# A change to a kernel

A Trainium2 kernel in raw Bass. Each change is traced through the code before it is run; then its result is given, and at the end why.

## The inputs

From the reference program:

~~~python
kernel_name = 'mk_vit_tower_d1_tok_img768_r4_87a2d4'
~~~

The reference program's inputs, by name, type and shape:

~~~text
x: float32 [16, 3, 96, 96]
L0_tok_proj_w: float32 [192, 768]
L0_tok_proj_b: float32 [192]
L0_tok_cls_token: float32 [1, 1, 192]
L0_tok_pos_embedding: float32 [1, 37, 192]
L0_attn_W_qkv: float32 [192, 576]
L0_attn_W_proj: float32 [192, 192]
L0_attn_b_proj: float32 [192]
L0_attn_gamma: float32 [192]
L0_attn_beta: float32 [192]
L0_attn_random_features: float32 [64, 16]
L0_ffn_router_w: float32 [8, 192]
L0_ffn_w1: float32 [8, 192, 768]
L0_ffn_w2: float32 [8, 768, 192]
~~~

## The kernel

This version passes the check below.

~~~python
from contextlib import ExitStack
import numpy as np
import concourse.bass as bass
from concourse import mybir
from concourse.alu_op_type import AluOpType as ALU
ACT = mybir.ActivationFunctionType
AX = mybir.AxisListType
F32 = mybir.dt.float32
F32R = mybir.dt.float32r
B, C, IMG, PATCH = 16, 3, 96, 16
NP = (IMG // PATCH) ** 2
N = NP + 1
TOK = B * N
HALF = TOK // 2
D = 192
DR = D - 128
KC = PATCH * PATCH * C // 128
T = -(-TOK // 128)
TP = 128 * T
LAST = TOK - 128 * (T - 1)
H, DH, M = 12, 16, 64
PAIRS = H // 2
HG = 4
NG = H // HG
IT = 3
S = -(-B // IT)
VW = DH + 1
E, F = 8, 768
FC = F // 128
WB = 2 * 128 + D
LN_EPS = 1e-5
DEN_EPS = 1e-6
A_QK, A_V, A_RF, A_MASK = 0, NG * 128, NG * 128 + D, NG * 128 + D + HG * M
A_END = A_MASK + 4
B_P, B_R, B_GAM, B_BET, B_TRI = 0, D, D + E, 2 * D + E, 3 * D + E
B_END = B_TRI + E * E
R_QK, R_V, R_P, R_R = 0, NG * 128, NG * 128 + D, NG * 128 + 2 * D
R_END = R_R + E
def vit_tower(nc, xT, embed_w, pos_w, ident_w, att_a, att_b, att_r, expert_w, out):
    ctx = ExitStack()
    with ctx:
        def sb(name, shape, dt=F32):
            return ctx.enter_context(nc.sbuf_tensor(name, shape, dt))
        def psum(name, shape):
            return ctx.enter_context(nc.psum_tensor(name, shape, F32))
        def sem(name):
            return ctx.enter_context(nc.semaphore(name))
        tokP = psum("tokP", [128, 2, 512])
        turnP = psum("turnP", [128, 2, 512])
        featP = psum("featP", [128, 2, 2, 512])
        ident = sb("ident", [128, 128])
        wa = sb("wa", [128, A_END])
        wb = sb("wb", [128, B_END])
        wr = sb("wr", [DR + 1, R_END])
        h = sb("h", [128, T, D])
        hb = sb("hb", [128, T, D])
        xn1 = sb("xn1", [128, T, D])
        xTa = sb("xTa", [128, TP])
        xTb = sb("xTb", [DR, TP])
        nmr = sb("nmr", [128, T])
        stat = sb("stat", [128, 3, T, 6])
        mv = sb("mv", [128, 3, T, 2])
        ve = sb("ve", [128, 3, T])
        rstd = sb("rstd", [128, 3, T])
        mhalf = sb("mhalf", [128, 1])
        den = sb("den", [128, 4, 2 * H])
        rden = sb("rden", [128, 4, 2 * H])
        oTa = sb("oTa", [128, TP])
        oTb = sb("oTb", [DR + 1, TP])
        res = sb("res", [128, T, D])
        xn2 = sb("xn2", [128, T, 256])
        lmax = sb("lmax", [128, T])
        lg = sb("lg", [128, T, E])
        pe_ = sb("pexp", [128, T, E])
        psumr = sb("psumr", [128, T])
        prec = sb("prec", [128, T])
        prob = sb("prob", [128, T, E])
        beats = sb("beats", [128, T, E, E])
        ties = sb("ties", [128, T, E, E])
        rank = sb("rank", [128, T, E])
        gate = sb("gate", [128, T, E])
        x2 = sb("x2", [128, 2, TP])
        x2h = sb("x2h", [128, 2, TP], F32R)
        x2l = sb("x2l", [128, TP], F32R)
        w_raw = sb("w_raw", [128, 2, FC, WB])
        whl = sb("whl", [128, 2, FC, 2, WB], F32R)
        wh, wl = whl[:, :, :, 0, :], whl[:, :, :, 1, :]
        attention = ExitStack()
        def early_sb(name, shape):
            return attention.enter_context(nc.sbuf_tensor(name, shape, F32))
        with ExitStack() as embedding:
            x_sb = embedding.enter_context(nc.sbuf_tensor("x_sb", [128, T, KC * 128], F32))
            embed_sb = embedding.enter_context(nc.sbuf_tensor("embed_sb", [128, KC, D], F32))
            pos_sb = embedding.enter_context(nc.sbuf_tensor("pos_sb", [N + 2, D + TP], F32))
        qp = early_sb("qp", [128, PAIRS, TOK])
        qa = early_sb("qa", [128, NG, TOK])
        ka = early_sb("ka", [128, NG, TOK])
        kp = early_sb("kp", [IT * N, 2, H * M])
        vm = early_sb("vm", [IT * N, 2, IT, H, VW])
        kv = early_sb("kv", [128, B, PAIRS, 2 * VW])
        o = early_sb("o", [128, 4, 2 * H, DH])
        attention.close()
        act_full = sb("act_full", [128, 2, TOK])
        res_low = sb("res_low", [128, T, D])
        hh = sb("hh", [128, 2, FC, TOK], F32R)
        hl = sb("hl", [128, 2, FC, TOK], F32R)
        x_landed = [sem(f"x_landed{t}") for t in range(T)]
        embed_landed = sem("embed_landed")
        pos_landed = sem("pos_landed")
        ident_landed = sem("ident_landed")
        wa_landed = sem("wa_landed")
        wb_landed = sem("wb_landed")
        wr_landed = sem("wr_landed")
        w_landed = [sem(f"w_landed{u}") for u in range(2)]
        w_high = sem("w_high")
        w_split = sem("w_split")
        x2_high = sem("x2_high")
        x2_split = sem("x2_split")
        hid_split = sem("hid_split")
        out_stored = sem("out_stored")
        pool_const = sem("pool_const")
        embed_done = sem("embed_done")
        h_ready = sem("h_ready")
        ve_ready = [sem(f"ve_ready{n}") for n in range(3)]
        rstd_ready = [sem(f"rstd_ready{n}") for n in range(3)]
        hb_ready = sem("hb_ready")
        xn_ready = sem("xn_ready")
        turned = sem("turned")
        xT_ready = sem("xT_ready")
        x2_ready = sem("x2_ready")
        qk_done = sem("qk_done")
        q_copied = sem("q_copied")
        k_copied = sem("k_copied")
        q_ready = sem("q_ready")
        k_ready = sem("k_ready")
        v_done = sem("v_done")
        vm_ready = sem("vm_ready")
        kproj_done = sem("kproj_done")
        qproj_done = sem("qproj_done")
        kp_ready = sem("kp_ready")
        qp_ready = sem("qp_ready")
        kv_done = sem("kv_done")
        kv_low = sem("kv_low")
        kv_high = sem("kv_high")
        att_done = sem("att_done")
        bank_cleared = sem("bank_cleared")
        nmr_ready = sem("nmr_ready")
        xn2_ready = sem("xn2_ready")
        y_done = sem("y_done")
        o_ready = sem("o_ready")
        o_turned = sem("o_turned")
        oT_ready = sem("oT_ready")
        router_done = sem("router_done")
        lg_ready = sem("lg_ready")
        pexp_ready = sem("pexp_ready")
        up_done = sem("up_done")
        hid_ready = sem("hid_ready")
        down_done = sem("down_done")
        summed = sem("summed")
        res_ready = sem("res_ready")
        dve_step = sem("dve_step")
        def y_tile(t):
            return featP[:, t // 2, t % 2, 0:D] if t < 4 else tokP[:, 1, 0:D]
        block = ctx.enter_context(nc.Block())
        @block.sync
        def _(sp):
            sp.dma_start(embed_sb[:].rearrange("p c d -> p (c d)"), embed_w).then_inc(embed_landed, 16)
            sp.dma_start(x_sb[:, 0, :], xT[0]).then_inc(x_landed[0], 16)
            sp.dma_start(pos_sb[:], pos_w).then_inc(pos_landed, 16)
            sp.dma_start(x_sb[:, 1, :], xT[1]).then_inc(x_landed[1], 16)
            sp.dma_start(ident[:], ident_w).then_inc(ident_landed, 16)
            sp.dma_start(x_sb[:, 2, :], xT[2]).then_inc(x_landed[2], 16)
            sp.dma_start(x_sb[:, 3, :], xT[3]).then_inc(x_landed[3], 16)
            sp.dma_start(wr[:], att_r).then_inc(wr_landed, 16)
            sp.dma_start(x_sb[:, 4, :], xT[4]).then_inc(x_landed[4], 16)
            sp.dma_start(wa[:], att_a).then_inc(wa_landed, 16)
            sp.dma_start(wb[:], att_b).then_inc(wb_landed, 16)
            for k in range(2):
                sp.dma_start(w_raw[:, k].rearrange("p c w -> p (c w)"), expert_w[k]).then_inc(w_landed[k], 16)
            def load(k, u):
                sp.wait_ge(w_split, (k - 1) * FC)
                src = expert_w[k] if isinstance(k, int) else expert_w[bass.ds(k, 1)].rearrange("k p w -> (k p) w")
                sp.dma_start(w_raw[:, u].rearrange("p c w -> p (c w)"), src).then_inc(w_landed[u], 16)
            with sp.Fori(1, E // 2) as i:
                load(i * 2, 0)
                load(i * 2 + 1, 1)
            load(E, 0)
            for t in range(T):
                n = 128 if t < T - 1 else LAST
                sp.wait_ge(res_ready, t + 1)
                sp.dma_start(out[128 * t:128 * t + n, :], res[0:n, t, :]).then_inc(out_stored, 16)
            sp.wait_ge(out_stored, 16 * T)
        @block.gpsimd
        def _(pool):
            nc.gpsimd.memset(mhalf[:], -0.5).then_inc(pool_const, 1)
            nc.gpsimd.memset(kv[:], 0.0).then_inc(pool_const, 1)
            nc.gpsimd.memset(oTa[:, TOK:TP], 0.0).then_inc(pool_const, 1)
            nc.gpsimd.memset(oTb[0:DR, TOK:TP], 0.0).then_inc(pool_const, 1)
            pool.wait_ge(pool_const, 4)
            nc.gpsimd.memset(oTb[DR:DR + 1, :], 1.0).then_inc(pool_const, 1)
            pool.wait_ge(pool_const, 5)
            def inverse_root(norm, t):
                pool.wait_ge(ve_ready[norm], t + 1)
                nc.gpsimd.tensor_tensor(rstd[:, norm, t:t + 1], ve[:, norm, t:t + 1], mhalf[:], ALU.pow).then_inc(rstd_ready[norm], 1)
            for t in range(T):
                inverse_root(0, t)
            pool.wait_ge(wb_landed, 16)
            for t in range(T):
                nc.gpsimd.tensor_tensor(hb[:, t, :], h[:, t, :], wb[:, B_BET:B_BET + D], ALU.add).then_inc(hb_ready, 1)
            for t in range(T + 1):
                if t < T:
                    inverse_root(1, t)
                if t >= 1:
                    inverse_root(2, t - 1)
        @block.scalar
        def _(act):
            for t in range(T + 1):
                if t < T:
                    act.wait_ge(embed_done, t + 1)
                    nc.scalar.copy(h[:, t, :], tokP[:, t % 2, 0:D]).then_inc(h_ready, 1)
                if t >= 1:
                    act.wait_ge(turned, t)
                    c = slice(128 * (t - 1), 128 * t)
                    nc.scalar.copy(xTa[:, c], turnP[:, (t - 1) % 2, 0:128]).then_inc(xT_ready, 1)
                    nc.scalar.copy(xTb[:, c], turnP[0:DR, (t - 1) % 2, 128:256]).then_inc(xT_ready, 1)
            for i in range(2 * NG):
                n, g = i // NG, i % NG
                c = slice(HALF * n, HALF * (n + 1))
                act.wait_ge(qk_done, i + 1)
                nc.scalar.copy(ka[0:64, g, c], featP[64:128, (i // 2) % 2, i % 2, 0:HALF]).then_inc(k_copied, 1)
                act.wait_ge(k_copied, i + 1)
                nc.scalar.activation(ka[64:128, g, c], ka[0:64, g, c], ACT.Square).then_inc(k_ready, 1)
            def kv_rows_high(s):
                n = min(IT, B - IT * s)
                act.wait_ge(kv_done, s + 1)
                nc.scalar.activation(
                    kv[64:128, IT * s:IT * s + n, :, VW:2 * VW].rearrange("p i h v -> p h i v"),
                    turnP[64:128].rearrange("p b (h c) -> p (b h) c", c=128)[:, 0:PAIRS, 0:2 * VW * n].rearrange("p h (i v) -> p h i v", i=n)[:, :, :, VW:2 * VW],
                    ACT.Copy, scale=1.0 / M).then_inc(kv_high, 1)
            def high(k, u, j, cols=slice(0, WB)):
                nc.scalar.copy(wh[:, u, j, cols], w_raw[:, u, j, cols]).then_inc(w_high, 1)
            act.wait_ge(pool_const, 5)
            act.wait_ge(w_landed[0], 16)
            act.wait_ge(w_landed[1], 16)
            for s in range(S):
                rows = min(IT, B - IT * s) * N
                act.wait_ge(kproj_done, s + 1)
                if s >= 2:
                    act.wait_ge(kv_done, s - 1)
                nc.scalar.activation(kp[0:rows, s % 2, :], featP[0:rows, 0].rearrange("p b c -> p (b c)")[:, 0:H * M], ACT.Exp).then_inc(kp_ready, 1)
                act.wait_ge(qproj_done, s + 1)
                nc.scalar.activation(qp[:, s, :].rearrange("p (n t) -> p n t", n=2), featP[:, 1, :, 0:HALF], ACT.Exp).then_inc(qp_ready, 1)
                if s >= 1:
                    kv_rows_high(s - 1)
                high(0, 0, s, slice(0, 256))
            kv_rows_high(S - 1)
            def take_oT(k):
                act.wait_ge(o_turned, k + 1)
                c = slice(4 * N * k, 4 * N * (k + 1))
                for dst, at, rows in ((oTa, 0, 128), (oTb, 256, DR)):
                    nc.scalar.copy(dst[0:rows, c].rearrange("p (i n) -> p i n", n=N),
                                   turnP[0:rows, k % 2, at:at + 256].rearrange("p (i n) -> p i n", n=64)[:, :, 0:N]).then_inc(oT_ready, 1)
            for j in range(FC):
                high(1, 1, j)
            for k in range(4):
                take_oT(k)
            for t in range(T + 1):
                if t < T:
                    act.wait_ge(nmr_ready, t + 1)
                    nc.scalar.activation(xn2[:, t, 0:D], res[:, t, :], ACT.Identity, bias=nmr[:, t:t + 1],
                                         scale=rstd[:, 2, t:t + 1]).then_inc(xn2_ready, 1)
                    nc.scalar.activation(xn2[:, t, D:256], res[:, t, 128:D], ACT.Identity, bias=nmr[:, t:t + 1],
                                         scale=rstd[:, 2, t:t + 1]).then_inc(xn2_ready, 1)
                if t >= 1:
                    act.wait_ge(turned, T + t)
                    c = slice(128 * (t - 1), 128 * t)
                    src = turnP[:, (t - 1) % 2, 0:256].rearrange("p (h n) -> p h n", h=2)
                    nc.scalar.copy(x2h[:, :, c], src).then_inc(x2_high, 1)
                    nc.scalar.copy(x2[:, :, c], src).then_inc(x2_ready, 1)
            act.wait_ge(lg_ready, 1)
            nc.scalar.activation(pe_[:], lg[:], ACT.Exp).then_inc(pexp_ready, 1)
            def gelu(e, u, j, first=False):
                act.wait_ge(up_done, e * FC + j + 1)
                src = featP[:, j % 2, :, 0:HALF]
                nc.scalar.activation(hh[:, u, j, 0:TOK].rearrange("p (n t) -> p n t", n=2), src, ACT.Gelu_apprx_tanh)
                if not (first and j < 2):
                    act.wait_ge(hid_split, e * FC + j - 1)
                nc.scalar.activation(act_full[:, j % 2, :].rearrange("p (n t) -> p n t", n=2), src,
                                     ACT.Gelu_apprx_tanh).then_inc(hid_ready, 1)
            def stage(e, u, first=False):
                act.wait_ge(w_landed[u], (e - u) * 8 + 32)
                act.wait_ge(up_done if first else down_done, FC if first else e * T)
                for j in range(FC):
                    high(e + 2, u, j)
                    gelu(e + 1, 1 - u, j)
            for j in range(FC):
                gelu(0, 0, j, True)
            stage(0, 0, True)
            with act.Fori(1, E // 2) as i:
                stage(i * 2 - 1, 1)
                stage(i * 2, 0)
        @block.tensor
        def _(pe):
            def turn(t):
                pe.wait_ge(xn_ready, t + 1)
                if t >= 2:
                    pe.wait_ge(xT_ready, 2 * (t - 1))
                pe.transpose(turnP[:, t % 2, 0:128], xn1[:, t, 0:128], ident[:])
                pe.transpose(turnP[0:DR, t % 2, 128:256], xn1[:, t, 128:D], ident[:]).then_inc(turned, 1)
            pe.wait_ge(embed_landed, 16)
            for t in range(T):
                if t < T:
                    pe.wait_ge(x_landed[t], 16)
                    if t >= 2:
                        pe.wait_ge(h_ready, t - 1)
                    for c in range(KC):
                        pe.matmul(tokP[:, t % 2, 0:D], x_sb[:, t, 128 * c:128 * (c + 1)], embed_sb[:, c, :], start=(c == 0), stop=False)
                    if t == 0:
                        pe.wait_ge(pos_landed, 16)
                    pe.matmul(tokP[:, t % 2, 0:D], pos_sb[:, D + 128 * t:D + 128 * (t + 1)], pos_sb[:, 0:D], start=False, stop=True).then_inc(embed_done, 1)
                if t == 2:
                    pe.wait_ge(ident_landed, 16)
                if t >= 2:
                    turn(t - 2)
            pe.wait_ge(wa_landed, 16)
            pe.wait_ge(wr_landed, 16)
            for i in range(2 * NG):
                n, g = i // NG, i % NG
                if i in (1, 2):
                    turn(T - 3 + i)
                pe.wait_ge(xT_ready, 2 * (3 if n == 0 else T))
                if i >= 4:
                    pe.wait_ge(q_copied, i - 3)
                    pe.wait_ge(k_copied, i - 3)
                c = slice(HALF * n, HALF * (n + 1))
                bank = featP[:, (i // 2) % 2, i % 2, 0:HALF]
                pe.matmul(bank, wa[:, A_QK + 128 * g:A_QK + 128 * (g + 1)], xTa[:, c], start=True, stop=False)
                pe.matmul(bank, wr[0:DR, R_QK + 128 * g:R_QK + 128 * (g + 1)], xTb[:, c], start=False, stop=True).then_inc(qk_done, 1)
            def key_sums(s):
                n = min(IT, B - IT * s)
                pe.wait_ge(kp_ready, s + 1)
                pe.wait_ge(vm_ready, s + 1)
                if s >= 1:
                    pe.wait_ge(kv_low, s)
                    pe.wait_ge(kv_high, s)
                for p in range(PAIRS):
                    mm = pe.matmul(turnP[:, p // 4, 128 * (p % 4):128 * (p % 4) + 2 * VW * n].rearrange("p (i v) -> p i v", i=n),
                                   kp[0:n * N, s % 2, 128 * p:128 * (p + 1)],
                                   vm[0:n * N, s % 2, 0:n, 2 * p:2 * p + 2, :].rearrange("p i h v -> p i (h v)"), start=True, stop=True)
                mm.then_inc(kv_done, 1)
            def values(s):
                rows = min(IT, B - IT * s) * N
                c = slice(IT * N * s, IT * N * s + rows)
                if s >= 2:
                    pe.wait_ge(vm_ready, s - 1)
                pe.matmul(tokP[0:rows, s % 2, 0:D], xTa[:, c], wa[:, A_V:A_V + D], start=True, stop=False)
                pe.matmul(tokP[0:rows, s % 2, 0:D], xTb[:, c], wr[0:DR, R_V:R_V + D], start=False, stop=True).then_inc(v_done, 1)
            values(0)
            values(1)
            for s in range(S):
                rows = min(IT, B - IT * s) * N
                c = slice(IT * N * s, IT * N * s + rows)
                if s == 0:
                    pe.wait_ge(k_ready, 2 * NG)
                    pe.wait_ge(q_ready, 2 * NG)
                else:
                    pe.wait_ge(kp_ready, s)
                for g in range(NG):
                    mm = pe.matmul(featP[0:rows, 0, g // 2, 256 * (g % 2):256 * (g % 2) + HG * M], ka[:, g, c], wa[:, A_RF:A_RF + HG * M], start=True, stop=True)
                mm.then_inc(kproj_done, 1)
                if s >= 1:
                    pe.wait_ge(qp_ready, s)
                for n in range(2):
                    mm = pe.matmul(featP[:, 1, n, 0:HALF], wa[:, A_RF + 128 * (s % 2):A_RF + 128 * (s % 2 + 1)],
                                   qa[:, s // 2, HALF * n:HALF * (n + 1)], start=True, stop=True)
                mm.then_inc(qproj_done, 1)
                if s >= 1:
                    key_sums(s - 1)
                if s + 2 < S:
                    values(s + 2)
            key_sums(S - 1)
            pe.wait_ge(qp_ready, S)
            pe.wait_ge(kv_low, S)
            pe.wait_ge(kv_high, S)
            pe.wait_ge(bank_cleared, 1)
            def turn_o(k):
                pe.wait_ge(o_ready, k + 1)
                if k >= 2:
                    pe.wait_ge(oT_ready, 2 * (k - 1))
                for gg in range(2):
                    f = o[:, k, H * gg:H * (gg + 1), :].rearrange("p h d -> p (h d)")
                    pe.transpose(turnP[:, k % 2, 128 * gg:128 * (gg + 1)], f[:, 0:128], ident[:])
                    mm = pe.transpose(turnP[0:DR, k % 2, 256 + 128 * gg:256 + 128 * (gg + 1)], f[:, 128:D], ident[:])
                mm.then_inc(o_turned, 1)
            for k in range(4):
                for gg in range(2):
                    for half in range(2):
                        b = 4 * k + 2 * gg + half
                        for p in range(PAIRS):
                            at = 2 * VW * (PAIRS * gg + p)
                            mm = pe.matmul(featP[64 * half:64 * half + N, k // 2, k % 2, at:at + 2 * VW],
                                           qp[:, p, N * b:N * (b + 1)], kv[:, b, p, :], start=True, stop=True)
                mm.then_inc(att_done, 1)
                if k >= 1:
                    turn_o(k - 1)
            turn_o(3)
            pe.wait_ge(wb_landed, 16)
            for t in range(T):
                pe.wait_ge(oT_ready, 2 * (-(-min(128 * (t + 1), TOK) // (4 * N))))
                c = slice(128 * t, 128 * (t + 1))
                y = y_tile(t)
                pe.matmul(y, ident[:], xn1[:, t, :], start=True, stop=False)
                pe.matmul(y, oTa[:, c], wb[:, B_P:B_P + D], start=False, stop=False)
                pe.matmul(y, oTb[:, c], wr[:, R_P:R_P + D], start=False, stop=True).then_inc(y_done, 1)
            for t in range(T + 1):
                if t < T:
                    pe.wait_ge(xn2_ready, 2 * (t + 1))
                    if t >= 2:
                        pe.wait_ge(x2_ready, t - 1)
                    pe.transpose(turnP[:, t % 2, 0:128], xn2[:, t, 0:128], ident[:])
                    pe.transpose(turnP[:, t % 2, 128:256], xn2[:, t, 128:256], ident[:]).then_inc(turned, 1)
                if t >= 1:
                    pe.wait_ge(x2_ready, t)
                    c = slice(128 * (t - 1), 128 * t)
                    logits = tokP[:, 0, E * (t - 1):E * t]
                    pe.matmul(logits, x2[:, 0, c], wb[:, B_R:B_R + E], start=True, stop=False)
                    pe.matmul(logits, x2[0:DR, 1, c], wr[0:DR, R_R:R_R + E], start=False, stop=True).then_inc(router_done, 1)
            def up(e, u, j, first=False):
                pe.wait_ge(w_split, e * FC + j + 1)
                if not (first and j < 2):
                    pe.wait_ge(hid_ready, e * FC + j - 1)
                a, b = slice(0, 128), slice(128, 256)
                terms = [(wh[:, u, j, a], x2h[:, 0]), (wh[:, u, j, a], x2l[:]), (wl[:, u, j, a], x2h[:, 0]),
                         (wh[:, u, j, b], x2h[:, 1]),
                         (wl[0:DR, u, j, b], x2h[0:DR, 1])]
                for k, (weights, x) in enumerate(terms):
                    for n in range(2):
                        mm = pe.matmul(featP[:, j % 2, n, 0:HALF], weights, x[:, HALF * n:HALF * (n + 1)],
                                       start=(k == 0), stop=(k == len(terms) - 1))
                mm.then_inc(up_done, 1)
            def down(e, u, t, first=False):
                if t == 0:
                    pe.wait_ge(w_split, e * FC + 2 * FC)
                    pe.wait_ge(hid_split, e * FC + FC)
                bank = (u * T + t) % 2
                if first and t < 2:
                    if t == 0:
                        pe.wait_ge(lg_ready, 1)
                else:
                    pe.wait_ge(summed, e * T + t - 1)
                n = 128 if t < T - 1 else LAST
                c = slice(128 * t, 128 * t + n)
                w = slice(256, WB)
                for j in range(FC):
                    pe.matmul(tokP[0:n, bank, 0:2 * D].rearrange("p (k d) -> p k d", k=2), hh[:, u, j, c], whl[:, 1 - u, j, :, w],
                              start=(j == 0), stop=(j == FC - 1), skip_group_check=True)
                    mm = pe.matmul(tokP[0:n, bank, 0:D], hl[:, u, j, c], wh[:, 1 - u, j, w], start=False, stop=(j == FC - 1), skip_group_check=True)
                mm.then_inc(down_done, 1)
            def stage(e, u, first=False):
                for j in range(FC):
                    up(e + 1, 1 - u, j)
                    if j >= 1:
                        down(e, u, j - 1, first)
            pe.wait_ge(x2_split, T)
            for j in range(FC):
                up(0, 0, j, True)
            stage(0, 0, True)
            with pe.Fori(1, E // 2) as i:
                stage(i * 2 - 1, 1)
                stage(i * 2, 0)
            for t in range(T):
                down(E - 1, 1, t)
        @block.vector
        def _(dve):
            steps = [0]
            def mark(ins):
                steps[0] += 1
                ins.then_inc(dve_step, 1)
                return steps[0]
            def link(ins):
                dve.wait_ge(dve_step, mark(ins))
            def moments(norm, t, src):
                link(nc.vector.bn_stats(stat[:, norm, t, :], src))
                link(nc.vector.bn_aggr(mv[:, norm, t, :], stat[:, norm, t, :]))
                add_eps(norm, t)
            def add_eps(norm, t):
                nc.vector.tensor_scalar(ve[:, norm, t:t + 1], mv[:, norm, t, 1:2], LN_EPS, None, ALU.add).then_inc(ve_ready[norm], 1)
            def normalise(norm, t, src, dst):
                dve.wait_ge(rstd_ready[norm], t + 1)
                nc.vector.tensor_scalar(dst[:, t, :], src[:, t, :], mv[:, norm, t, 0:1], rstd[:, norm, t:t + 1],
                                        ALU.subtract, ALU.mult).then_inc(xn_ready, 1)
            nc.vector.memset(featP[:, :, :, HALF:2 * H * VW], 0.0).then_inc(bank_cleared, 1)
            for t in range(T + 1):
                if t < T:
                    dve.wait_ge(h_ready, t + 1)
                    moments(0, t, h[:, t, :])
                if t >= 1:
                    normalise(0, t - 1, h, xn1)
            dve.wait_ge(wa_landed, 16)
            for u in range(2):
                nc.vector.tensor_copy(vm[:, u, :, :, DH:VW].rearrange("p i h v -> p i (h v)"),
                                      wa[0:IT * N, A_MASK:A_MASK + IT].unsqueeze(2).broadcast_to([IT * N, IT, H]))
            for i in range(2 * NG):
                n, g = i // NG, i % NG
                c = slice(HALF * n, HALF * (n + 1))
                dve.wait_ge(qk_done, i + 1)
                nc.vector.tensor_copy(qa[0:64, g, c], featP[0:64, (i // 2) % 2, i % 2, 0:HALF]).then_inc(q_copied, 1)
                dve.wait_ge(q_copied, i + 1)
                nc.vector.tensor_tensor(qa[64:128, g, c], qa[0:64, g, c], qa[0:64, g, c], ALU.mult).then_inc(q_ready, 1)
            def mask_values(s):
                n = min(IT, B - IT * s)
                rows = n * N
                dve.wait_ge(v_done, s + 1)
                if s >= 2:
                    dve.wait_ge(kv_done, s - 1)
                nc.vector.tensor_tensor(
                    vm[0:rows, s % 2, 0:n, :, 0:DH],
                    tokP[0:rows, s % 2, 0:D].rearrange("p (h d) -> p h d", d=DH).unsqueeze(1).broadcast_to([rows, n, H, DH]),
                    wa[0:rows, A_MASK:A_MASK + n].unsqueeze(2).unsqueeze(3).broadcast_to([rows, n, H, DH]),
                    ALU.mult).then_inc(vm_ready, 1)
            def kv_rows_low(s):
                n = min(IT, B - IT * s)
                dve.wait_ge(kv_done, s + 1)
                nc.vector.tensor_scalar(
                    kv[0:64, IT * s:IT * s + n, :, 0:VW].rearrange("p i h v -> p h i v"),
                    turnP[0:64].rearrange("p b (h c) -> p (b h) c", c=128)[:, 0:PAIRS, 0:2 * VW * n].rearrange("p h (i v) -> p h i v", i=n)[:, :, :, 0:VW],
                    1.0 / M, None, ALU.mult).then_inc(kv_low, 1)
            def low(k, u, j, cols=slice(0, WB)):
                dve.wait_ge(w_high, k * FC + j + 1)
                nc.vector.tensor_tensor(wl[:, u, j, cols], w_raw[:, u, j, cols], wh[:, u, j, cols].bitcast(F32), ALU.subtract).then_inc(w_split, 1)
            dve.wait_ge(pool_const, 5)
            for s in range(S):
                mask_values(s)
                if s >= 1:
                    kv_rows_low(s - 1)
                    low(0, 0, s - 1, slice(0, 256))
            kv_rows_low(S - 1)
            low(0, 0, S - 1, slice(0, 256))
            for k in range(4):
                dve.wait_ge(att_done, k + 1)
                both = featP[:, k // 2, k % 2, 0:2 * H * VW].rearrange("p (h v) -> p h v", v=VW)
                link(nc.vector.tensor_scalar(den[:, k, :].unsqueeze(2), both[:, :, DH:VW], DEN_EPS, None, ALU.add))
                link(nc.vector.reciprocal(rden[:, k, :], den[:, k, :]))
                nc.vector.tensor_tensor(o[:, k], both[:, :, 0:DH], rden[:, k, :].unsqueeze(2).broadcast_to([128, 2 * H, DH]),
                                        ALU.mult).then_inc(o_ready, 1)
                low(1, 1, k)
            dve.wait_ge(wb_landed, 16)
            dve.wait_ge(hb_ready, T)
            def x2_low(t):
                c = slice(128 * t, 128 * (t + 1))
                dve.wait_ge(x2_ready, t + 1)
                nc.vector.tensor_tensor(x2l[:, c], x2[:, 0, c], x2h[:, 0, c].bitcast(F32), ALU.subtract)
                nc.vector.tensor_tensor(x2h[64:128, 1, c], x2[64:128, 1, c], x2h[64:128, 1, c].bitcast(F32), ALU.subtract).then_inc(x2_split, 1)
            mark_of = {}
            def need(*what):
                dve.wait_ge(dve_step, mark_of[what])
            for t in range(T + 2):
                a, b, c = t, t - 1, t - 2
                if a < T:
                    dve.wait_ge(y_done, a + 1)
                    mark_of["stats1", a] = mark(nc.vector.bn_stats(stat[:, 1, a, :], y_tile(a)))
                if 0 <= b < T:
                    dve.wait_ge(rstd_ready[1], b + 1)
                    mark_of["affine", b] = mark(nc.vector.scalar_tensor_tensor(
                        out=res[:, b, :], in0=y_tile(b), scalar=mv[:, 1, b, 0:1], in1=wb[:, B_GAM:B_GAM + D], op0=ALU.subtract, op1=ALU.mult))
                if a < T:
                    need("stats1", a)
                    mark_of["mean1", a] = mark(nc.vector.bn_aggr(mv[:, 1, a, :], stat[:, 1, a, :]))
                if 0 <= b < T:
                    need("affine", b)
                    mark_of["residual", b] = mark(nc.vector.scalar_tensor_tensor(
                        out=res[:, b, :], in0=res[:, b, :], scalar=rstd[:, 1, b:b + 1], in1=hb[:, b, :], op0=ALU.mult, op1=ALU.add))
                if a < T:
                    need("mean1", a)
                    add_eps(1, a)
                if 0 <= c < T:
                    dve.wait_ge(rstd_ready[2], c + 1)
                    nc.vector.scalar_tensor_tensor(out=nmr[:, c:c + 1], in0=mv[:, 2, c, 0:1], scalar=-1.0, in1=rstd[:, 2, c:c + 1],
                                                   op0=ALU.mult, op1=ALU.mult).then_inc(nmr_ready, 1)
                if 0 <= b < T:
                    need("residual", b)
                    mark_of["stats2", b] = mark(nc.vector.bn_stats(stat[:, 2, b, :], res[:, b, :]))
                if 0 <= b < T:
                    need("stats2", b)
                    mark_of["mean2", b] = mark(nc.vector.bn_aggr(mv[:, 2, b, :], stat[:, 2, b, :]))
                    need("mean2", b)
                    add_eps(2, b)
            for j in (4, 5):
                low(1, 1, j)
            for t in range(T):
                x2_low(t)
            def hidden_low(e, u, j):
                dve.wait_ge(hid_ready, e * FC + j + 1)
                nc.vector.tensor_tensor(hl[:, u, j, 0:TOK], act_full[:, j % 2, :], hh[:, u, j, 0:TOK].bitcast(F32), ALU.subtract).then_inc(hid_split, 1)
            dve.wait_ge(router_done, T)
            logits = tokP[:, 0, 0:T * E].rearrange("p (t e) -> p t e", e=E)
            link(nc.vector.tensor_reduce(lmax[:].unsqueeze(2), logits, AX.X, ALU.max))
            nc.vector.tensor_tensor(lg[:], logits, lmax[:].unsqueeze(2).broadcast_to([128, T, E]), ALU.subtract).then_inc(lg_ready, 1)
            hidden_low(0, 0, 0)
            dve.wait_ge(pexp_ready, 1)
            link(nc.vector.tensor_reduce(psumr[:].unsqueeze(2), pe_[:], AX.X, ALU.add))
            link(nc.vector.reciprocal(prec[:], psumr[:]))
            link(nc.vector.tensor_tensor(prob[:], pe_[:], prec[:].unsqueeze(2).broadcast_to([128, T, E]), ALU.mult))
            hidden_low(0, 0, 1)
            other = prob[:].unsqueeze(2).broadcast_to([128, T, E, E])
            own = prob[:].unsqueeze(3).broadcast_to([128, T, E, E])
            nc.vector.tensor_tensor(beats[:], other, own, ALU.is_gt)
            link(nc.vector.tensor_tensor(ties[:], other, own, ALU.is_equal))
            hidden_low(0, 0, 2)
            earlier = wb[:, B_TRI:B_TRI + E * E].rearrange("p (a b) -> p a b", b=E).unsqueeze(1).broadcast_to([128, T, E, E])
            link(nc.vector.tensor_tensor(ties[:], ties[:], earlier, ALU.mult))
            hidden_low(0, 0, 3)
            link(nc.vector.tensor_tensor(beats[:], beats[:], ties[:], ALU.add))
            hidden_low(0, 0, 4)
            link(nc.vector.tensor_reduce(rank[:].unsqueeze(3), beats[:], AX.X, ALU.add))
            link(nc.vector.scalar_tensor_tensor(out=gate[:], in0=rank[:], scalar=2.0, in1=prob[:], op0=ALU.is_lt, op1=ALU.mult))
            hidden_low(0, 0, 5)
            def add_expert(e, u, t, first=False):
                bank = (u * T + t) % 2
                dve.wait_ge(down_done, e * T + t + 1)
                n = 128 if t < T - 1 else LAST
                g = gate[0:n, t, e:e + 1] if isinstance(e, int) else gate[0:n, t, bass.ds(e, 1)]
                total, total_low = res[0:n, t, :], res_low[0:n, t, :]
                nc.vector.scalar_tensor_tensor(out=total, in0=tokP[0:n, bank, 0:D], scalar=g, in1=total, op0=ALU.mult, op1=ALU.add)
                if first:
                    last = nc.vector.tensor_scalar(total_low, tokP[0:n, bank, D:2 * D], g, None, ALU.mult)
                else:
                    last = nc.vector.scalar_tensor_tensor(out=total_low, in0=tokP[0:n, bank, D:2 * D], scalar=g, in1=total_low,
                                                          op0=ALU.mult, op1=ALU.add)
                last.then_inc(summed, 1)
            def stage(e, u, first=False):
                for j in range(FC):
                    low(e + 2, u, j)
                    hidden_low(e + 1, 1 - u, j)
                    if j >= 1:
                        if j == 1 and not first:
                            dve.wait_ge(summed, e * T)
                        add_expert(e, u, j - 1, first)
            stage(0, 0, True)
            with dve.Fori(1, E // 2) as i:
                stage(i * 2 - 1, 1)
                stage(i * 2, 0)
            dve.wait_ge(summed, (E - 1) * T)
            for t in range(T):
                add_expert(E - 1, 1, t)
                dve.wait_ge(summed, (E - 1) * T + t + 1)
                n = 128 if t < T - 1 else LAST
                nc.vector.tensor_tensor(res[0:n, t, :], res[0:n, t, :], res_low[0:n, t, :], ALU.add).then_inc(res_ready, 1)
def kernel(x, L0_tok_proj_w, L0_tok_proj_b, L0_tok_cls_token, L0_tok_pos_embedding, L0_attn_W_qkv, L0_attn_W_proj,
           L0_attn_b_proj, L0_attn_gamma, L0_attn_beta, L0_attn_random_features, L0_ffn_router_w, L0_ffn_w1, L0_ffn_w2):
    import concourse.bacc as bacc
    from concourse.bass_utils import run_bass_kernel_spmd
    f32 = np.float32
    def rows(a, n):
        return np.concatenate([a, np.zeros((n - a.shape[0], a.shape[1]), f32)])
    hp = IMG // PATCH
    patches = np.asarray(x).reshape(B, C, hp, PATCH, hp, PATCH).transpose(1, 3, 5, 0, 2, 4).reshape(KC * 128, B, NP)
    xT = np.zeros((KC * 128, TP), f32)
    xT[:, :TOK].reshape(KC * 128, B, N)[:, :, 1:] = patches
    xT = xT.reshape(KC, 128, T, 128).transpose(2, 1, 0, 3).reshape(T, 128, KC * 128)
    embed_w = np.asarray(L0_tok_proj_w).T.reshape(KC, 128, D).transpose(1, 0, 2).reshape(128, KC * D)
    token = np.arange(TP)
    pick = np.zeros((N + 2, TP), f32)
    pick[token[:TOK] % N, token[:TOK]] = 1
    pick[N, :TOK] = token[:TOK] % N == 0
    pick[N + 1, :TOK] = token[:TOK] % N != 0
    pos_w = np.concatenate([np.concatenate([np.asarray(L0_tok_pos_embedding)[0], np.asarray(L0_tok_cls_token)[0],
                                            np.asarray(L0_tok_proj_b)[None]]), pick], axis=1)
    w = np.asarray(L0_attn_W_qkv)
    g = HG * DH
    w_qk = np.concatenate([w[:, D * part + g * i:D * part + g * (i + 1)] for i in range(NG) for part in (0, 1)], axis=1)
    w_v = w[:, 2 * D:]
    rf = np.zeros((128, HG * M), f32)
    for i in range(HG):
        rf[DH * i:DH * (i + 1), M * i:M * (i + 1)] = np.asarray(L0_attn_random_features).T
        rf[64 + DH * i:64 + DH * (i + 1), M * i:M * (i + 1)] = -0.5
    image = np.zeros((128, 4), f32)
    image[np.arange(IT * N), np.arange(IT * N) // N] = 1
    w_p = np.asarray(L0_attn_W_proj)
    w_r = np.asarray(L0_ffn_router_w).T
    wide = [np.broadcast_to(np.asarray(a).reshape(1, -1), (128, a.size))
            for a in (L0_attn_gamma, L0_attn_beta, np.tril(np.ones((E, E), f32), -1))]
    att_a = np.concatenate([w_qk[:128], w_v[:128], rf, image], axis=1)
    att_b = np.concatenate([w_p[:128], w_r[:128], *wide], axis=1)
    att_r = np.concatenate([rows(w_qk[128:], DR + 1), rows(w_v[128:], DR + 1),
                            np.concatenate([w_p[128:], np.asarray(L0_attn_b_proj)[None]]), rows(w_r[128:], DR + 1)], axis=1)
    w1 = np.asarray(L0_ffn_w1).reshape(E, D, FC, 128)
    w2 = np.asarray(L0_ffn_w2).reshape(E, FC, 128, D).transpose(0, 2, 1, 3)
    expert_w = np.zeros((E + 1, 128, FC, WB), f32)
    expert_w[:E, :, :, 0:128] = w1[:, :128]
    expert_w[:E, :DR, :, 128:256] = w1[:, 128:]
    expert_w[:E, DR:, :, 128:256] = w1[:, 128:]
    expert_w[1:, :, :, 256:] = w2
    expert_w = expert_w.reshape(E + 1, 128, FC * WB)
    nc = bacc.Bacc("TRN2", target_bir_lowering=False, num_devices=1)
    arrays, args = {}, []
    for name, a in (("xT", xT), ("embed_w", embed_w), ("pos_w", pos_w), ("ident_w", np.eye(128, dtype=f32)), ("att_a", att_a),
                    ("att_b", att_b), ("att_r", att_r), ("expert_w", expert_w)):
        arrays[name] = np.ascontiguousarray(a)
        args.append(nc.dram_tensor(name, a.shape, F32, kind="ExternalInput").ap())
    args.append(nc.dram_tensor("out", (TOK, D), F32, kind="ExternalOutput").ap())
    vit_tower(nc, *args)
    r = run_bass_kernel_spmd(nc, [arrays], core_ids=[0])
    return r.results[0]["out"].reshape(B, N, D)
~~~

## The check

Each version is built for the chip and then run in the instruction-level simulator with its race detector on. The run must end, and the outputs must be finite and agree with the reference within bounds. A version can fail by a data race, a semaphore race, a deadlock, NaN or inf, wrong values, a read of memory that it has not written, or a refusal by the build. The simulator fills memory that was never written with NaN and refuses most reads of bytes that still belong to an earlier tile.

## Change 1, to the kernel above

~~~diff
--- before.py
+++ after.py
@@ -105,7 +105,8 @@
         hh = sb("hh", [128, 2, FC, TOK], F32R)
         hl = sb("hl", [128, 2, FC, TOK], F32R)
         x_landed = [sem(f"x_landed{t}") for t in range(T)]
-        embed_landed = sem("embed_landed")
+        embed_landed = [sem(f"embed_landed{n}") for n in range(2)]
+        first_landed = [sem(f"first_landed{n}") for n in range(2)]
         pos_landed = sem("pos_landed")
         ident_landed = sem("ident_landed")
         wa_landed = sem("wa_landed")
@@ -164,8 +165,11 @@
         block = ctx.enter_context(nc.Block())
         @block.sync
         def _(sp):
-            sp.dma_start(embed_sb[:].rearrange("p c d -> p (c d)"), embed_w).then_inc(embed_landed, 16)
-            sp.dma_start(x_sb[:, 0, :], xT[0]).then_inc(x_landed[0], 16)
+            for half in range(2):
+                c, w = KC * 128 // 2, KC * D // 2
+                sp.dma_start(embed_sb[:].rearrange("p c d -> p (c d)")[:, w * half:w * (half + 1)],
+                             embed_w[:, w * half:w * (half + 1)]).then_inc(embed_landed[half], 16)
+                sp.dma_start(x_sb[:, 0, c * half:c * (half + 1)], xT[0][:, c * half:c * (half + 1)]).then_inc(first_landed[half], 16)
             sp.dma_start(pos_sb[:], pos_w).then_inc(pos_landed, 16)
             sp.dma_start(x_sb[:, 1, :], xT[1]).then_inc(x_landed[1], 16)
             sp.dma_start(ident[:], ident_w).then_inc(ident_landed, 16)
@@ -181,6 +185,7 @@
                 sp.wait_ge(w_split, (k - 1) * FC)
                 src = expert_w[k] if isinstance(k, int) else expert_w[bass.ds(k, 1)].rearrange("k p w -> (k p) w")
                 sp.dma_start(w_raw[:, u].rearrange("p c w -> p (c w)"), src).then_inc(w_landed[u], 16)
+            sp.wait_ge(w_split, 2 * FC)
             with sp.Fori(1, E // 2) as i:
                 load(i * 2, 0)
                 load(i * 2 + 1, 1)
@@ -253,6 +258,7 @@
                 if s >= 1:
                     kv_rows_high(s - 1)
                 high(0, 0, s, slice(0, 256))
+                high(1, 1, s)
             kv_rows_high(S - 1)
             def take_oT(k):
                 act.wait_ge(o_turned, k + 1)
@@ -260,8 +266,6 @@
                 for dst, at, rows in ((oTa, 0, 128), (oTb, 256, DR)):
                     nc.scalar.copy(dst[0:rows, c].rearrange("p (i n) -> p i n", n=N),
                                    turnP[0:rows, k % 2, at:at + 256].rearrange("p (i n) -> p i n", n=64)[:, :, 0:N]).then_inc(oT_ready, 1)
-            for j in range(FC):
-                high(1, 1, j)
             for k in range(4):
                 take_oT(k)
             for t in range(T + 1):
@@ -307,13 +311,16 @@
                     pe.wait_ge(xT_ready, 2 * (t - 1))
                 pe.transpose(turnP[:, t % 2, 0:128], xn1[:, t, 0:128], ident[:])
                 pe.transpose(turnP[0:DR, t % 2, 128:256], xn1[:, t, 128:D], ident[:]).then_inc(turned, 1)
-            pe.wait_ge(embed_landed, 16)
             for t in range(T):
                 if t < T:
-                    pe.wait_ge(x_landed[t], 16)
+                    if t > 0:
+                        pe.wait_ge(x_landed[t], 16)
                     if t >= 2:
                         pe.wait_ge(h_ready, t - 1)
                     for c in range(KC):
+                        if t == 0 and c % (KC // 2) == 0:
+                            pe.wait_ge(embed_landed[c // (KC // 2)], 16)
+                            pe.wait_ge(first_landed[c // (KC // 2)], 16)
                         pe.matmul(tokP[:, t % 2, 0:D], x_sb[:, t, 128 * c:128 * (c + 1)], embed_sb[:, c, :], start=(c == 0), stop=False)
                     if t == 0:
                         pe.wait_ge(pos_landed, 16)
@@ -383,6 +390,23 @@
             pe.wait_ge(kv_low, S)
             pe.wait_ge(kv_high, S)
             pe.wait_ge(bank_cleared, 1)
+            def router(t):
+                pe.wait_ge(x2_ready, t + 1)
+                c = slice(128 * t, 128 * (t + 1))
+                logits = tokP[:, 0, E * t:E * (t + 1)]
+                pe.matmul(logits, x2[:, 0, c], wb[:, B_R:B_R + E], start=True, stop=False)
+                pe.matmul(logits, x2[0:DR, 1, c], wr[0:DR, R_R:R_R + E], start=False, stop=True).then_inc(router_done, 1)
+            def project(t):
+                if t == 0:
+                    pe.wait_ge(wb_landed, 16)
+                if t == T - 1:
+                    pe.wait_ge(vm_ready, S)
+                pe.wait_ge(oT_ready, 2 * (-(-min(128 * (t + 1), TOK) // (4 * N))))
+                c = slice(128 * t, 128 * (t + 1))
+                y = y_tile(t)
+                pe.matmul(y, ident[:], xn1[:, t, :], start=True, stop=False)
+                pe.matmul(y, oTa[:, c], wb[:, B_P:B_P + D], start=False, stop=False)
+                pe.matmul(y, oTb[:, c], wr[:, R_P:R_P + D], start=False, stop=True).then_inc(y_done, 1)
             def turn_o(k):
                 pe.wait_ge(o_ready, k + 1)
                 if k >= 2:
@@ -403,16 +427,12 @@
                 mm.then_inc(att_done, 1)
                 if k >= 1:
                     turn_o(k - 1)
+                if k >= 2:
+                    project(k - 2)
             turn_o(3)
-            pe.wait_ge(wb_landed, 16)
+            for t in range(2, T):
+                project(t)
             for t in range(T):
-                pe.wait_ge(oT_ready, 2 * (-(-min(128 * (t + 1), TOK) // (4 * N))))
-                c = slice(128 * t, 128 * (t + 1))
-                y = y_tile(t)
-                pe.matmul(y, ident[:], xn1[:, t, :], start=True, stop=False)
-                pe.matmul(y, oTa[:, c], wb[:, B_P:B_P + D], start=False, stop=False)
-                pe.matmul(y, oTb[:, c], wr[:, R_P:R_P + D], start=False, stop=True).then_inc(y_done, 1)
-            for t in range(T + 1):
                 if t < T:
                     pe.wait_ge(xn2_ready, 2 * (t + 1))
                     if t >= 2:
@@ -420,13 +440,9 @@
                     pe.transpose(turnP[:, t % 2, 0:128], xn2[:, t, 0:128], ident[:])
                     pe.transpose(turnP[:, t % 2, 128:256], xn2[:, t, 128:256], ident[:]).then_inc(turned, 1)
                 if t >= 1:
-                    pe.wait_ge(x2_ready, t)
-                    c = slice(128 * (t - 1), 128 * t)
-                    logits = tokP[:, 0, E * (t - 1):E * t]
-                    pe.matmul(logits, x2[:, 0, c], wb[:, B_R:B_R + E], start=True, stop=False)
-                    pe.matmul(logits, x2[0:DR, 1, c], wr[0:DR, R_R:R_R + E], start=False, stop=True).then_inc(router_done, 1)
-            def up(e, u, j, first=False):
-                pe.wait_ge(w_split, e * FC + j + 1)
+                    router(t - 1)
+            def up(e, u, j, first=False, halves=(0, 1)):
+                pe.wait_ge(w_split, 2 * j + 1 if first else e * FC + j + 1)
                 if not (first and j < 2):
                     pe.wait_ge(hid_ready, e * FC + j - 1)
                 a, b = slice(0, 128), slice(128, 256)
@@ -434,10 +450,11 @@
                          (wh[:, u, j, b], x2h[:, 1]),
                          (wl[0:DR, u, j, b], x2h[0:DR, 1])]
                 for k, (weights, x) in enumerate(terms):
-                    for n in range(2):
+                    for n in halves:
                         mm = pe.matmul(featP[:, j % 2, n, 0:HALF], weights, x[:, HALF * n:HALF * (n + 1)],
                                        start=(k == 0), stop=(k == len(terms) - 1))
-                mm.then_inc(up_done, 1)
+                if 1 in halves:
+                    mm.then_inc(up_done, 1)
             def down(e, u, t, first=False):
                 if t == 0:
                     pe.wait_ge(w_split, e * FC + 2 * FC)
@@ -461,9 +478,13 @@
                     up(e + 1, 1 - u, j)
                     if j >= 1:
                         down(e, u, j - 1, first)
+            pe.wait_ge(x2_split, 3)
+            for j in range(2):
+                up(0, 0, j, True, (0,))
+            router(T - 1)
             pe.wait_ge(x2_split, T)
             for j in range(FC):
-                up(0, 0, j, True)
+                up(0, 0, j, True, (1,) if j < 2 else (0, 1))
             stage(0, 0, True)
             with pe.Fori(1, E // 2) as i:
                 stage(i * 2 - 1, 1)
@@ -526,7 +547,7 @@
                     turnP[0:64].rearrange("p b (h c) -> p (b h) c", c=128)[:, 0:PAIRS, 0:2 * VW * n].rearrange("p h (i v) -> p h i v", i=n)[:, :, :, 0:VW],
                     1.0 / M, None, ALU.mult).then_inc(kv_low, 1)
             def low(k, u, j, cols=slice(0, WB)):
-                dve.wait_ge(w_high, k * FC + j + 1)
+                dve.wait_ge(w_high, 2 * j + k + 1 if isinstance(k, int) and k < 2 else k * FC + j + 1)
                 nc.vector.tensor_tensor(wl[:, u, j, cols], w_raw[:, u, j, cols], wh[:, u, j, cols].bitcast(F32), ALU.subtract).then_inc(w_split, 1)
             dve.wait_ge(pool_const, 5)
             for s in range(S):
@@ -534,8 +555,10 @@
                 if s >= 1:
                     kv_rows_low(s - 1)
                     low(0, 0, s - 1, slice(0, 256))
+                    low(1, 1, s - 1)
             kv_rows_low(S - 1)
             low(0, 0, S - 1, slice(0, 256))
+            low(1, 1, S - 1)
             for k in range(4):
                 dve.wait_ge(att_done, k + 1)
                 both = featP[:, k // 2, k % 2, 0:2 * H * VW].rearrange("p (h v) -> p h v", v=VW)
@@ -543,7 +566,6 @@
                 link(nc.vector.reciprocal(rden[:, k, :], den[:, k, :]))
                 nc.vector.tensor_tensor(o[:, k], both[:, :, 0:DH], rden[:, k, :].unsqueeze(2).broadcast_to([128, 2 * H, DH]),
                                         ALU.mult).then_inc(o_ready, 1)
-                low(1, 1, k)
             dve.wait_ge(wb_landed, 16)
             dve.wait_ge(hb_ready, T)
             def x2_low(t):
@@ -554,8 +576,8 @@
             mark_of = {}
             def need(*what):
                 dve.wait_ge(dve_step, mark_of[what])
-            for t in range(T + 2):
-                a, b, c = t, t - 1, t - 2
+            for t in range(T + 4):
+                a, b, c, d = t, t - 1, t - 2, t - 4
                 if a < T:
                     dve.wait_ge(y_done, a + 1)
                     mark_of["stats1", a] = mark(nc.vector.bn_stats(stat[:, 1, a, :], y_tile(a)))
@@ -585,10 +607,8 @@
                     mark_of["mean2", b] = mark(nc.vector.bn_aggr(mv[:, 2, b, :], stat[:, 2, b, :]))
                     need("mean2", b)
                     add_eps(2, b)
-            for j in (4, 5):
-                low(1, 1, j)
-            for t in range(T):
-                x2_low(t)
+                if 0 <= d < T:
+                    x2_low(d)
             def hidden_low(e, u, j):
                 dve.wait_ge(hid_ready, e * FC + j + 1)
                 nc.vector.tensor_tensor(hl[:, u, j, 0:TOK], act_full[:, j % 2, :], hh[:, u, j, 0:TOK].bitcast(F32), ALU.subtract).then_inc(hid_split, 1)
~~~

### Trace

1. Diff, in order.
 - Semaphores: `embed_landed` becomes a list of two; `first_landed[2]` is new.
 - sync: the `embed_sb` and `x_sb[:, 0]` loads are split into halves. `wait_ge(w_split, 2 * FC)` is added before the load loop.
 - scalar: `high(1, 1, s)` moves into the `s` loop, touching `whl` slot 1 and `w_high`.
 - tensor, embedding: waits per half at c = 0 and 3.
 - tensor: `router(t)` and `project(t)` become functions. project(0) and project(1) run inside the attention loop on featP banks, and the last router is deferred.
 - `up` gets `halves` and a new first wait of `2 * j + 1`. Half 0 of j = 0, 1 runs at `x2_split` 3.
 - vector: `low` gets new `w_high` thresholds, `low(1, 1, ...)` moves, and `x2_low(d)` enters the statistics loop with d = t-4.

2. Split loads. KC = 6, so c = 384 and w = 576. Half 0 brings x columns 0:384 (c = 0..2) and embed 0:576 (c = 0..2 at D = 192). At t = 0, `c % 3 == 0` waits on index 0 at c = 0 and on index 1 at c = 3. Each semaphore has one DMA and one target of 16. Tiles t >= 1 run after both embed waits and wait on `x_landed[t]`. `x_landed[0]` is no longer waited on or incremented. No stale name remains, since `pe.wait_ge(embed_landed, 16)` is deleted.

3. `w_high`. S = ceil(16/3) = 6 = FC. ScalarE increments in the order (0,0), (1,0), (0,1), (1,1), and so on, so (k, j) reaches 2j+k+1. `low` waits exactly that: (0,0) 1, (1,0) 2, (0,3) 7, (1,5) 12. For k = 2 the old formula gives 13+j, which follows the 12 earlier ones. In the dynamic loop k is not an int, and the old formula still holds. Both landed waits precede the loop, so w_raw slot 1 is present.

4. `w_split`. VectorE emits low(0,j) as 2j+1 and low(1,j) as 2j+2. The first `up` waits 2j+1, which is exact. Does `up(1, 1, j)` with 6+j+1 still cover 2j+2? At j = 0 it is 7 against 2, at j = 3 10 against 8, at j = 5 12 against 12. It covers every j. `down(0)` waits 12.

5. Load reuse. load(2, 0) asks only for w_split 6, which under interleaving would mean j = 0..2 alone. The added `sp.wait_ge(w_split, 2 * FC)` raises that to 12, after every low of both slots and, through `w_high`, every high. load(3, 1) needs 12 and load(4, 0) needs 18, i.e. low(2) finished. load(8, 0) needs 42 = 7*6. Consistent.

6. Could the interleaved splits close a cycle? VectorE at s waits for w_high 2s, produced in ScalarE iteration s-1. That iteration needs kproj(s-1), qproj(s-1) and kv_done s-1. The last is key_sums(s-2), which needs vm_ready s-1 and kv_low s-2, both issued by VectorE before iteration s. At s = 1 ScalarE iteration 0 needs no kv_done. The final low(1,1,5) follows ScalarE iteration 5, which needs kv_done 5; key_sums(4) needs kv_low 4 and vm_ready 5, already given. No cycle.

7. project in the attention loop. TOK = 592 and 4N = 148. project(0) waits oT_ready 2, project(1) 4, project(2) 6, project(3) and project(4) 8. Columns 0:128 lie in the first 148; 128:256 lie in 0:296; 256:384 in 0:444; 384:512 and the tail in 0:592, with the padding zeroed by the pool.
 Is the target bank still being read? y_tile(0) is the bank of attention k = 0. oT_ready 2 follows o_turned 1, which follows o_ready 1, the last VectorE read of that bank. The same chain serves bank 1 with 4, bank 2 with 6 and bank 3 with 8. While project(0) writes bank 0, VectorE may read bank 2 of attention k = 2: different banks, so the collision rule of the Trainium skill's PSUM page is kept.
 For t = 4, tokP bank 1 was read by mask_values(5), closed by `vm_ready, S`.

8. Does project(0) at k = 2 deadlock? It needs take_oT(0), which needs o_turned 1, issued at k = 1. project(1) at k = 3 needs o_turned 2, from turn_o(1) at k = 2. ScalarE has no other obligation between. `wb_landed` depends only on the queue. Accumulation: each y starts with the identity matmul `start=True`, with no other open group in that bank.

9. x2_low inside the loop. x2_low(d) runs at t = d+4 and waits x2_ready d+1. ScalarE gives that in its iteration d+1, after nmr_ready d+2 when d+1 < T, which VectorE emits at t = d+3. For d = 0: nmr 1 at t = 3, x2_low at t = 4. For d = 3: nmr 4 at t = 6, x2_low at t = 7. For d = 4 at t = 8, only turned 2T is needed, from transpose 4, which waits xn2_ready 10 and x2_ready 3. `range(T + 4)` ends at t = 8. All other branches are guarded by a < T or 0 <= b, c < T. The mark counter is unaffected.
 PE in that loop: t = 4 does transpose 4, then router(3) waiting x2_ready 4, which ScalarE gives after nmr_ready 5 (VectorE t = 6). VectorE reaches t = 6 needing x2_ready 2 at t = 5. Free.

10. Early half-0 `up`. x2_split 3 covers columns 0:384, and the read is 0:296 of x2h and x2l. ScalarE and VectorE may still write 384:640, which is disjoint. Are featP[0][0] and featP[1][0], i.e. y_tile(0) and y_tile(2), free? x2_low(2) runs at t = 6, after affine(4) at t = 5, whose completion `need("affine", b)` waits. All y tiles are read. In-place rewriting of `x2h[64:128, 1, c]` for tiles 0..2 is done by x2_split 3.

11. Half 1. `(1,) if j < 2` completes banks [0][1] and [1][1], with `up_done` only there. TensorE completes matmuls in order, as its skill page states, so up_done 1 covers the earlier half 0. Half-0 groups have already stopped, and no start=True touches their banks before gelu: router(4) is in tokP bank 0 and the half-1 groups are in other banks. j = 2 rewrites bank pair 0 after hid_ready 1. up_done totals six, so `stage(0,0,True)` with FC holds.

12. router(4) deferred. Its x2 columns wait x2_ready 5; tokP bank 0 has no reader until router_done T. x2_low(4) does not depend on the router. VectorE's `router_done, T` and ScalarE's `lg_ready` follow it. PE reaches it after x2_split 3, which needs x2_ready 3. Earlier logits keep their data, since a start clears bits, not data.

13. Overlaid SBUF. hh, hl and act_full are still first written after lg_ready or up_done, beyond all attention reads; whl slot 1 lies outside the overlay, so splitting it earlier meets no live tensor.

14. Weighing: no fault found. The riskiest new access is the half-0 `up` into banks that held y_tile(0) and y_tile(2), closed by `pe.wait_ge(x2_split, 3)` together with VectorE's order. The second is slot reuse, closed by `sp.wait_ge(w_split, 2 * FC)`. The forecast is that this version passes.

Verdict before the run: it passes the check (chance of passing: 92 in 100).

### Result

The version passed the check.

## Why change 1 passed

A near version failed with a data race:

~~~text
RaceCondition: Single-core race (core 0)
WRITE(w_raw) without proper synchronization with prior op READ(w_raw) which is Activation instruction #45, but this WRITE is only synchronized with Activation instructions through #41. The current op is SDMA packets on HWDGE queue of SP (qSPDynamicHW) engines 0,1,2,3,4,5,6,7,8,9,10,11,12,13,14,15 (#15 on engine 0).
Prior Instruction I-238 : ACT TensorCopy out=[dt.float32r@whl_set+2688:[[10752, 128], [1, 256]]] in=[dt.float32@w_raw_set+1344:[[5376, 128], [1, 256]]]  update:S[w_high]++1
[cut]
~~~

From that version to this one:

~~~diff
--- before.py
+++ after.py
@@ -186,4 +186,5 @@
                 src = expert_w[k] if isinstance(k, int) else expert_w[bass.ds(k, 1)].rearrange("k p w -> (k p) w")
                 sp.dma_start(w_raw[:, u].rearrange("p c w -> p (c w)"), src).then_inc(w_landed[u], 16)
+            sp.wait_ge(w_split, 2 * FC)
             with sp.Fori(1, E // 2) as i:
                 load(i * 2, 0)
~~~

The easiest place to break was the refill of `w_raw`. `load(2, 0)` waits only for `w_split` at `(k - 1) * FC` = 6. That was enough while the six splits of expert 0 came first. Now `high(1, 1, s)` and `low(1, 1, s - 1)` alternate with them, so 6 means j = 0..2 of both slots, with j = 3..5 of slot 0 still unread. The added `sp.wait_ge(w_split, 2 * FC)` holds the queue until 12. By then all twelve `low` calls have finished, and each waited for its own `high`.

The near version differs by that line alone. The message names I-238, reading `w_raw_set+1344` for 256 columns. With `WB` = 448, 1344 is 3 * 448, so this is `high(0, 0, 3, slice(0, 256))`. The write was synchronized only through Activation #41 while the read is #45. Four instructions apart fits `high(1, 1, 2)`, then the two `Exp` activations, `kv_rows_high(2)` and the read. The write is `load(2, 0)`: it targets slot 0, and its threshold of 6 is reached by `low(1, 1, 2)`, which waited for `high(1, 1, 2)`, Activation #41.

The deciding rule comes from the code and the message: a count on a shared semaphore that one engine's compute instructions raise by 1 each stands for the first increments in that engine's issue order. Later loads need 12, 18 up to 42, and the old order holds for them.

The trace in hindsight. The forecast was right. Step 5 decided it: it recounted 6 as "j = 0..2 alone" and closed the refill with the wait for 12, the very line whose absence the near version's race exposes. Steps 3 and 4 support it with the exact thresholds 2j+k+1 and 2j+1. The result settles for the simulator the doubts on early `project`, `x2_low` in the loop, half-0 `up` and the late router. A chip run is not run.

To carry over. When increments of two streams on one counting semaphore are interleaved, recompute every wait on it, including those in the DMA queue whose lines did not change, and ask which reads each threshold now proves finished.
